# Correction write-back of the fused GNN layer: double-buffered z rows, completion semaphores split by parity, gather/add order on GpSimd, and how the later product tiles are spread over the turns

A Trainium2 kernel in raw Bass, reviewed for correctness before it was run.

## The reference

~~~python
import numpy as np
import jax
import jax.numpy as jnp
def _softmax(x, axis=-1):
    return jax.nn.softmax(x, axis=axis)
def _gelu(x):
    return jax.nn.gelu(x, approximate=True)
def _silu(x):
    return jax.nn.silu(x)
def _sigmoid(x):
    return jax.nn.sigmoid(x)
def _layernorm(x, axis=-1, eps=1e-05):
    m = jnp.mean(x, axis=axis, keepdims=True)
    v = jnp.var(x, axis=axis, keepdims=True)
    return (x - m) / jnp.sqrt(v + eps)
def _scatter_add(tgt, idx, src, axis=0):
    return tgt.at[idx].add(src)
def _segment_sum(src, seg, n):
    return jax.ops.segment_sum(src, seg, n)
kernel_name = 'mk_gnn_resnorm_d1_gnn_r32_ecaa13'
def setup_inputs(seed: int=0):
    np.random.seed(seed)
    _w = jnp.asarray
    def _rec_inputs():
        import jax
        import jax.numpy as jnp
        _gk = jax.random.key(seed)
        x = -7.329e-05 + 0.9999 * jax.random.normal(jax.random.fold_in(_gk, 1), (50000, 512), jnp.float32)
        _s = jax.random.randint(jax.random.fold_in(_gk, 2), (12500,), 0, 50000, jnp.int32)
        _d = jax.random.randint(jax.random.fold_in(_gk, 3), (12500,), 0, 50000, jnp.int32)
        _loop = jnp.arange(50000, dtype=jnp.int32)
        src = jnp.concatenate([_s, _d, _loop])
        dst = jnp.concatenate([_d, _s, _loop])
        _o = jnp.argsort(dst, stable=True)
        src = src[_o]
        dst = dst[_o]
        return (x, src, dst)
    x, src, dst = _rec_inputs()
    def _L0_gnn_setup():
        import jax, jax.numpy as jnp
        import numpy as np
        N = 3125
        E = 25000
        D_IN = 512
        D_OUT = 512
        EPS = 1e-05
        key = jax.random.key(seed)
        k = jax.random.split(key, 7)
        x = jax.random.normal(k[0], (N, D_IN), dtype=jnp.float32)
        edge_index = jax.random.randint(k[1], (2, E), 0, N, dtype=jnp.int64)
        W_l = jax.random.normal(k[2], (D_OUT, D_IN), dtype=jnp.float32) * 0.02
        b_l = jnp.zeros((D_OUT,), dtype=jnp.float32)
        W_r = jax.random.normal(k[3], (D_OUT, D_IN), dtype=jnp.float32) * 0.02
        gamma = jnp.ones((D_OUT,), dtype=jnp.float32)
        beta = jnp.zeros((D_OUT,), dtype=jnp.float32)
        return {'x': x, 'edge_index': edge_index, 'W_l': W_l, 'b_l': b_l, 'W_r': W_r, 'gamma': gamma, 'beta': beta}
    _L0_gnn_all = _L0_gnn_setup()
    _L0_gnn_in = {k: v for k, v in _L0_gnn_all.items() if k in ('W_l', 'b_l', 'W_r', 'gamma', 'beta')}
    del _L0_gnn_all
    return {'x': x, 'src': src, 'dst': dst, 'L0_gnn_W_l': _L0_gnn_in['W_l'], 'L0_gnn_b_l': _L0_gnn_in['b_l'], 'L0_gnn_W_r': _L0_gnn_in['W_r'], 'L0_gnn_gamma': _L0_gnn_in['gamma'], 'L0_gnn_beta': _L0_gnn_in['beta']}
def reference(x, src, dst, L0_gnn_W_l, L0_gnn_b_l, L0_gnn_W_r, L0_gnn_gamma, L0_gnn_beta):
    import jax
    import jax.numpy as jnp
    def _L0_gnn_ref(x, edge_index, W_l, b_l, W_r, gamma, beta):
        import jax, jax.numpy as jnp
        import numpy as np
        N = 3125
        E = 25000
        D_IN = 512
        D_OUT = 512
        EPS = 1e-05
        n = x.shape[0]
        src, dst = (edge_index[0], edge_index[1])
        summed = jax.ops.segment_sum(x[src], dst, num_segments=n)
        cnt = jax.ops.segment_sum(jnp.ones((src.shape[0],), x.dtype), dst, num_segments=n)
        aggr = summed / jnp.maximum(cnt, 1.0)[:, None]
        h = aggr @ W_l.T + b_l + x @ W_r.T
        mu = jnp.mean(h, axis=0)
        var = jnp.mean(jnp.square(h - mu), axis=0)
        h_norm = (h - mu) * jax.lax.rsqrt(var + EPS) * gamma + beta
        return jax.nn.relu(h_norm)
    edge_index = jnp.stack([src, dst])
    x = _layernorm(x + _L0_gnn_ref(x, edge_index, L0_gnn_W_l, L0_gnn_b_l, L0_gnn_W_r, L0_gnn_gamma, L0_gnn_beta), axis=-1)
    return x
_drawn_inputs = setup_inputs
def setup_inputs(seed=0):
    import zlib
    import numpy as np
    out = dict(_drawn_inputs(seed))
    spreads = {'L0_gnn_b_l': (0.0, 0.1), 'L0_gnn_gamma': (1.0, 0.2), 'L0_gnn_beta': (0.0, 0.1)}
    factors = {}
    for name, (base, spread) in spreads.items():
        noise = np.random.default_rng([zlib.crc32(name.encode()), seed]).standard_normal(out[name].shape)
        drawn = base * np.exp(spread * noise) if base else spread * noise
        out[name] = jnp.asarray(drawn.astype(out[name].dtype))
    for name, factor in factors.items():
        out[name] = (out[name] * factor).astype(out[name].dtype)
    return out
~~~

## The kernel before

This version passed the check below.

Parts that the change does not touch are left out, as marked.

~~~python
from contextlib import ExitStack
import concourse.bass as bass
from concourse import mybir
ALU = mybir.AluOpType
ACT = mybir.ActivationFunctionType
AX = mybir.AxisListType
F32 = mybir.dt.float32
F32R = mybir.dt.float32r
BF16 = mybir.dt.bfloat16
I32 = mybir.dt.int32
U32 = mybir.dt.uint32
P = 128
TG = 5
GR = TG * P
PW = 2 * P
WIN = 10
HW = (6, 7)
HOTS = sum(HW)
H1 = WIN - HW[1]
FRONT = 8
EARLY = 2
BEHIND = 1
REACH = 3
LAG = 3
EMPTY = 1 << 16
EPS = 1e-5
NB2 = 9
def largest_divisor(n, most):
    return max(k for k in range(1, most + 1) if n % k == 0)
def kernel_body(
    nc, x, xT_whole, xT_part, src, dst, wT_l, b_l, wT_r, gamma, beta, out
):
    N, D = x.shape
    E = src.shape[0]
    KC = D // P
    G = N // GR
    LAST = N - G * GR
    U = G
    TILES = -(-N // P)
    LAST_ROWS = N - (TILES - 1) * P
    EB = largest_divisor(E, P)
    NB = E // EB
    BP = largest_divisor(NB, P)
    BC = NB // BP
    HALF = WIN // 2 * U
    assert D == KC * P and KC * P == 512 and 0 < LAST <= P and N + 2 * P < EMPTY and HALF <= 512
    assert G % 2 == 0 and (G - FRONT) % 2 == 0 and WIN * EB >= PW and G > FRONT + 8 and NB2 < G - 2
    CW = D + 8
    sum_dram = nc.dram_tensor("sum_scratch", (N, CW), F32).ap()
    mean_dram = nc.dram_tensor("mean_scratch", (N, D), F32).ap()
    h_dram = nc.dram_tensor("h_scratch", (N + 2 * P, D), F32).ap()
# ... lines 52 to 63 left out
    with ExitStack() as ctx:
        def sem(name):
            return ctx.enter_context(nc.semaphore(name))
        def allocator(stack, side="left"):
            return lambda name, shape, dt: stack.enter_context(nc.sbuf_tensor(name, shape, dt, side=side))
        def ps(name):
            return ctx.enter_context(nc.psum_tensor(name, [P, 512], F32))
# ... lines 71 to 103 left out
        si = s1("si", [P, 4, 2], U32)
        wgt = s1("wgt", [P, 4, 2], F32)
        ndeg = s1("ndeg", [P, 4, 2], F32)
        zero = ExitStack()
# ... lines 108 to 141 left out
        right = ExitStack()
        sr = allocator(right, "right")
        acc1 = sr("acc1", [P, TG, D], F32)
        acc2 = sr("acc2", [P, TG, D], F32)
        hs = sr("hs", [P, 2, TG, D], F32)
        dT_hi = [sr(f"dT_hi{h}", [P, KC, P], F32R) for h in range(2)]
        dT_lo = [sr(f"dT_lo{h}", [P, KC, P], F32R) for h in range(2)]
        general = ExitStack()
        sg = allocator(general, "right")
        e_src = sg("e_src", [P, 1], U32)
        e_dst = sg("e_dst", [P, 1], U32)
        e_row = sg("e_row", [P, P], U32)
        e_dst_f = sg("e_dst_f", [P, 1], F32)
        e_row_f = sg("e_row_f", [P, P], F32)
        iota_0 = sg("iota_0", [P, P], F32)
        part_g = sg("part_g", [P, 1], F32)
        same = sg("same", [P, P], F32)
        earlier = sg("earlier", [P, P], F32)
        repeated = sg("repeated", [P, 1], F32)
        e_write = sg("e_write", [P, 1], U32)
        e_x = sg("e_x", [P, CW], F32)
        e_sum = sg("e_sum", [P, CW], F32)
        e_count = sg("e_count", [P, 1], F32)
        general.close()
        xn = sr("xn", [P, 2, D], F32)
        xf = sr("xf", [P, 2, 2, D], F32)
        xe = sr("xe", [P, D], F32)
        xe_hi = sr("xe_hi", [P, D], F32R)
        xe_lo = sr("xe_lo", [P, D], F32R)
        dd = sr("dd", [P, 2, D], F32)
        zz = sr("zz", [P, 2, D], F32)
        spread = sr("spread", [P, PW], F32R)
        hot = sr("hot", [P, HOTS, P], BF16)
        hotx = sr("hotx", [P, WIN, P], BF16)
        right.close()
        one.close()
        s2 = allocator(ctx)
        EARLY2, KEPT = 2, 6
        hx = s2("hx", [P, NB2, 2, TG, D], F32)
        places = (0, 1, 3, 4, 5, 6, 2, 7, 8)
        hb = [hx[:, i, 0] for i in places]
        xb = [hx[:, i, 1] for i in places]
        bn = [hb[NB2 - 1][:, i, :] for i in range(5)]
        sum2 = s2("sum2", [P, 4, 8], F32)
        ssq2 = s2("ssq2", [P, 4, 8], F32)
        nm2 = s2("nm2", [P, 4, 8], F32)
        sd2 = s2("sd2", [P, 4, 8], F32)
        rs2 = s2("rs2", [P, 4, 8], F32)
        nr2 = s2("nr2", [P, 4, 8], F32)
        pd = [ps("pd0"), ps("pd1")]
        pe_, px, pz, psl, p6, p7 = (ps(n) for n in ("pe", "px", "pz", "psl", "p6", "p7"))
        banks = [(pe_, px), (pz, psl), (p6, p7)]
        spread_to, turned = (pe_, p6), (px, p7)
        turn = [pe_, px, pz, psl, *pd]
        inverse = [p7[:, 8 * r:8 * r + 8] for r in range(4)]
        s_wl_in, s_wr_in, s_src, s_dst, s_vec = (sem(n) for n in (
# ... lines 198 to 201 left out
        s_tot, s_base, s_before, s_first, s_pick = (sem(n) for n in (
            "blocks_counted", "blocks_summed", "blocks_before", "first_blocks", "picks_ready"))
        s_cast, s_parts, s_win, s_got = (sem(n) for n in ("parts_cast", "parts_ready", "windows_picked", "windows_copied"))
        s_slot0, s_rank, s_member, s_xrank = (sem(n) for n in (
            "slots_marked", "slots_ranked", "extras_marked", "extras_ranked"))
        s_cov, s_covs, s_flag, s_clear = (sem(n) for n in (
            "edges_covered", "cover_summed", "left_over_ready", "sums_cleared"))
        s_xt = [sem(f"xT_loaded{b}") for b in range(2)]
        s_xh, s_xlp, s_xld = sem("x_hi_ready"), sem("x_lo_by_pool"), sem("x_lo_by_vector")
        s_dm, s_ev = sem("h_summed"), sem("h_copied")
        s_st = [sem(f"h_stored{b}") for b in range(2)]
        s_hot, s_slot, s_ct, s_idx, s_wgt = (sem(n) for n in (
            "one_hots_built", "slots_filled", "slots_copied", "indices_ready", "weights_ready"))
        s_is = sem("index_steps")
        s_gn = [sem(f"rows_gathered{h}") for h in range(2)]
        s_gf = [sem(f"neighbours_gathered{h}") for h in range(2)]
        s_ge = sem("extras_gathered")
        s_go = sem("gather_allowed")
        s_t, s_xeh, s_xel, s_spread = (sem(n) for n in (
            "differences_begun", "extras_hi", "extras_lo", "spread_ready"))
        s_e, s_d, s_x, s_dh, s_dl, s_z, s_ze = (sem(n) for n in (
            "extras_spread", "differences_ready", "differences_transposed", "dT_hi_ready", "dT_lo_ready",
            "z_summed", "z_copied"))
        s_sc = [sem(f"z_added{h}") for h in range(2)]
        s_sl = [sem(f"h_loaded{b}") for b in range(2)]
        s_sl_end = [sem(f"h_end_loaded{i}") for i in range(3)]
        s_a1, s_sq, s_a2 = sem("sums_taken"), sem("squares_ready"), sem("squares_taken")
        s_fz, s_fzd = sem("dump_cleared"), sem("dump_set")
        s_zero, s_zf, s_blk, s_sle, s_eq, s_er, s_sg, s_ss, s_sp, s_sa, s_scg = (sem(n) for n in (
            "zeros_ready", "general_sums_cleared", "block_free", "edges_loaded", "same_row_steps", "repeats_found",
            "sources_gathered", "sums_gathered", "block_summed", "sums_added", "sums_scattered"))
        s_ml, s_mc, s_mm, s_ms, s_mnext = (sem(n) for n in (
            "sums_loaded", "mean_steps", "means_ready", "means_stored", "means_written"))
        s_c = [sem(f"general_{n}") for n in ("loaded", "difference", "transposed", "hi", "lo", "product", "added",
                                             "stored", "squared", "taken")]
        s_done, s_bs, s_b1, s_b2, s_bnr = (sem(n) for n in (
            "phase_one_done", "columns_summed", "bn_vector", "bn_scalar", "bn_ready"))
        s_h2 = [sem(f"h2_loaded{i}") for i in range(NB2)]
        s_h2e = sem("h2_end_loaded")
        s_x2 = [sem(f"x2_loaded{i}") for i in range(NB2)]
        s_os = [sem(f"out_stored{i}") for i in range(NB2)]
        s_mul, s_add, s_y, s_nm, s_q2, s_sd, s_rs, s_oa, s_od, s_on = (sem(n) for n in (
            "scaled", "shifted", "y_ready", "mean_ready", "squares2_ready", "deviation_ready", "offset_ready",
            "normalised_by_act", "inverse_ready", "normalised_by_dve"))
        block = ctx.enter_context(nc.Block())
        def lo_by_dve(g):
            return KC * g - KC * FRONT + 1
        def turns():
            return range(-EARLY, G + LAG + 1)
        later = [(g, t) for g in range(FRONT, G + 1) for t in range(tiles_in(g))]
        def tiles_by(u):
            if u < 0:
                return TG * (u + EARLY + 1)
            return min(len(later), TG * EARLY - (TG * EARLY - len(later)) * (u + 1) // (U - REACH))
        def tiles_at(u):
            return later[tiles_by(u - 1):tiles_by(u)]
        def lows(u, places):
            return lambda place: [g + 1 for i, (later_by, at) in enumerate(places) if at == place
                                  for n, (g, t) in enumerate(tiles_at(u - later_by)) if n == i and t == 2 and g < G]
        def pair_at(u):
            return u if 0 <= u < U else None
        def sums_of(g):
            return h_out[:, g % 2] if isinstance(g, int) and G - 2 <= g < G else hs[:, g % 2]
        def read_back(g):
            return s_sl_end[g - G + 2] if isinstance(g, int) and g >= G - 2 else s_sl[g % 2]
        def sums_at(u):
            return u - LAG if 0 <= u - LAG <= G else None
        def fine(k):
            return k < 1 or k >= G - 1
        def pieces(k):
            return ((0, 2), (2, TG)) if k == G - 1 else ((0, tiles_in(k)),)
        def scales(k):
            return [(t, t + 1) for t in range(tiles_in(k))] if k < 2 or fine(k) else [(0, tiles_in(k))]
        def scaled(k, t):
            return sum(len(scales(j)) for j in range(k)) + 1 + [a <= t < b for a, b in scales(k)].index(True)
        def means(k, t):
            return sum(tiles_in(j) if fine(j) else 1 for j in range(k)) + 1 + (t if fine(k) else 0)
# ... lines 279 to 287 left out
        def _(sp):
# ... lines 289 to 295 left out
            load_xT(1)
            with nc.allow_non_contiguous_dma(reason="three short vectors, to each partition"):
                for m, v in enumerate((b_l, gamma, beta)):
                    sp.dma_start(vec_b[:, m], v.rearrange("(o f) -> o f", o=1).to_broadcast([P, D])).then_inc(s_vec, 16)
            sp.wait_ge(s_fz, 1)
            for h in range(2):
                sp.dma_start(h_dram[N + h * P:N + h * P + P, :], scale_b[:]).then_inc(s_fzd, 16)
            def after_group(g, b):
                if not isinstance(g, int) or g + 2 <= G:
                    sp.wait_ge(s_dm, TG * g + TG)
                    if isinstance(g, int) and g + 2 == G:
                        sp.dma_start(raw[:, b, :, 0:LAST], xT_part).then_inc(s_xt[b], 16)
                    else:
                        sp.dma_start(raw[:, b], xT_whole[g + 2]).then_inc(s_xt[b], 16)
                sp.wait_ge(s_ev, TG * g + tiles_in(g))
                sp.dma_start(group_of(h_dram, g), part_of(h_out[:, b], g)).then_inc(s_st[b], 16)
            for g in range(FRONT):
                after_group(g, g % 2)
            def load_sums(g):
                b = g % 2
                sp.wait_ge(s_st[b], stored(g))
                last = min(g + BEHIND, U - 1)
                for h in range(2):
                    sp.wait_ge(s_sc[h], 16 * (last + 1))
                if G - 2 <= g < G:
                    sp.wait_ge(s_st[0], stored(G))
                    sp.wait_ge(s_st[1], stored(G - 1))
                elif g >= 2:
                    sp.wait_ge(s_a2, g - 1 if g < G else G - 3)
                sp.dma_start(part_of(sums_of(g), g), group_of(h_dram, g)).then_inc(read_back(g), 16)
            def load2_h(k):
                i = k % NB2
                if k >= NB2:
                    sp.wait_ge(s_os[i], 16 * (k // NB2))
                for a, b in pieces(k):
                    sp.dma_start(piece(hb[i], k, a, b), piece_of(h_dram, k, a, b)).then_inc(s_h2[i] if a == 0 else s_h2e, 16)
            def load2_x(k):
                i = k % NB2
                sp.dma_start(part_of(xb[i], k), group_of(x, k)).then_inc(s_x2[i], 16)
            def load2(first, end):
                for k in range(first, end):
                    load2_h(k)
                    load2_x(k)
            sp.wait_ge(s_flag, 1)
            with sp.If(sp.value_load(left_over[0:1, 0:1], min_val=0, max_val=1) > 0):
                with sp.Fori(0, (G - FRONT) // 2 - 1) as q:
                    for b in range(2):
# ... lines 343 to 373 left out
                def correct(g):
                    sp.dma_start(part_of(hs[:, 0], g), group_of(mean_dram, g)).then_inc(s_c[0], 16)
                    sp.dma_start(part_of(hs[:, 1], g), group_of(x, g)).then_inc(s_c[0], 16)
                    sp.dma_start(part_of(h_out[:, 0], g), group_of(h_dram, g)).then_inc(s_c[0], 16)
                    sp.wait_ge(s_c[6], TG * g + tiles_in(g))
                    sp.dma_start(group_of(h_dram, g), part_of(h_out[:, 0], g)).then_inc(s_c[7], 16)
                    sp.wait_ge(s_c[7], 16 * g + 16)
                    sp.sem_inc(s_mnext, 1)
# ... lines 382 to 388 left out
            with sp.Else():
                for u in turns():
                    for g, t in tiles_at(u):
                        if t == tiles_in(g) - 1:
                            after_group(g, g % 2)
                    if sums_at(u + 1) is not None:
                        load_sums(sums_at(u + 1))
                    if u == U - 1:
# ... lines 397 to 422 left out
            for i in range(NB2):
                sp.wait_ge(s_os[i], 16 * sum(len(pieces(k)) for k in range(i, G + 1, NB2)))
        @block.tensor
        def _(pe):
# ... lines 427 to 538 left out
            def correction(u, h):
# ... lines 540 to 542 left out
                if 2 * u + h > 0:
                    pe.wait_ge(s_ze, 2 * u + h)
                times_wl(pz, P, h).then_inc(s_z, 1)
            def sum_columns(m, acc, tiles):
                for t in tiles:
# ... lines 548 to 550 left out
            with pe.If(pe.value_load(left_over[0:1, 0:1], min_val=0, max_val=1) > 0):
# ... lines 552 to 562 left out
                def correct(g, t):
# ... lines 564 to 572 left out
                    if t > 0 or not isinstance(g, int):
                        pe.wait_ge(s_c[6], TG * g + t)
                    times_wl(pz, n).then_inc(s_c[5], 1)
                pe.wait_ge(s_wll, KC)
                with pe.Fori(0, G) as g:
# ... lines 578 to 585 left out
            with pe.Else():
                for u in turns():
                    a, tiles = pair_at(u), tiles_at(u)
                    def plain(i):
                        for g, t in tiles[i:i + 1]:
                            product(g, g % 2, t)
                    if a is not None:
                        spread_extras(a, 0)
                    plain(0)
                    if a is not None:
                        spread_extras(a, 1)
                    plain(1)
                    if a is not None:
                        transpose_difference(a, 0)
                    plain(2)
                    if a is not None:
                        transpose_difference(a, 1)
                    if len(tiles) == TG:
                        plain(3)
                    if a is not None:
                        correction(a, 0)
                    plain(3 if len(tiles) < TG else 4)
                    if u + 2 < U:
                        fill_slots(u + 2)
                    if a is not None:
                        correction(a, 1)
                pe.wait_ge(s_a1, G)
# ... lines 613 to 620 left out
        def _(act):
            def x_high(g, b, kc):
                n = LAST if isinstance(g, int) and g == G else GR
                if kc == 0:
                    act.wait_ge(s_xt[b], 8 * (g - b) + 16)
                    if not isinstance(g, int) or g >= 2:
                        act.wait_ge(s_dm, TG * g - TG)
                act.activation(x_hi[:, b, kc, 0:n], raw[:, b, kc, 0:n], ACT.Copy).then_inc(s_xh, 1)
            def copy_h(g, b, t):
                n = rows_in(g)
                act.wait_ge(s_dm, TG * g + t + 1)
                if t == 0 and (not isinstance(g, int) or g >= 2):
                    act.wait_ge(s_st[b], 8 * (g - b))
                act.activation(h_out[0:n, b, t, :], pd[(b + t) % 2][0:n, :], ACT.Copy).then_inc(s_ev, 1)
            def copy_window(a):
                if a == 0:
                    act.wait_ge(s_cast, 1)
                act.wait_ge(s_win, 2 * a + 2)
                for j in range(2):
                    act.activation(got[0:EB, a, j * WIN // 2:(j + 1) * WIN // 2, :].rearrange("p w u -> p (w u)"),
                                   banks[a % 3][j][0:EB, 0:HALF], ACT.Copy).then_inc(s_got, 1)
            act.dma_start(src_i[:, :, 0:EB], src.rearrange("(c b p) -> b c p", b=BP, p=EB)).then_inc(s_src, 16)
            wide, block = EB + 2, BP * EB
# ... lines 644 to 653 left out
            for kc in range(KC):
                act.wait_ge(s_wc, kc + 1)
                act.activation(wc["hi"][:, kc, :], w_raw[:, 1, kc, :], ACT.Copy).then_inc(s_wch, 1)
            for kc in range(KC):
                x_high(1, 1, kc)
            between = {(2, 3): range(7)}
            for g in range(FRONT):
                for t in range(TG):
                    copy_h(g, g % 2, t)
                    if g >= 1 and t < KC:
                        x_high(g + 1, (g + 1) % 2, t)
                    if g == 0 and t < KC:
                        act.activation(wl["hi"][:, t, :], w_raw[:, 0, t, :], ACT.Copy).then_inc(s_wlh, 1)
                    for a in between.get((g, t), ()):
                        copy_window(a)
            def extras_high(u):
                act.wait_ge(s_ge, 16 * u + 16)
                if u > 0:
                    act.wait_ge(s_e, 2 * u)
                act.activation(xe_hi[:], xe[:], ACT.Copy).then_inc(s_xeh, 1)
            def difference_high(u, h):
                act.wait_ge(s_x, 2 * u + h + 1)
                if u > 0:
                    act.wait_ge(s_z, 2 * u + h - 1)
                act.activation(dT_hi[h][:].rearrange("p c r -> p (c r)"), turned[h][:], ACT.Copy).then_inc(s_dh, 1)
            def copy_z(u, h):
                act.wait_ge(s_z, 2 * u + h + 1)
                act.wait_ge(s_wgt, u + 1)
                if u > 0:
                    act.wait_ge(s_sc[h], 16 * u)
                act.activation(zz[:, h, :], pz[:], ACT.Copy, scale=wgt[:, u % 4, h:h + 1]).then_inc(s_ze, 1)
            def square(g, t):
                n = rows_in(g)
                if t == 0:
                    act.wait_ge(s_a1, g + 1)
                act.activation(sums_of(g)[0:n, t, :], sums_of(g)[0:n, t, :], ACT.Square).then_inc(s_sq, 1)
            act.wait_ge(s_flag, 1)
            with act.If(act.value_load(left_over[0:1, 0:1], min_val=0, max_val=1) > 0):
                with act.Fori(0, (G - FRONT) // 2 - 1) as q:
                    for b in range(2):
                        for t in range(TG):
                            copy_h(2 * q + (FRONT + b), b, t)
                            if t < KC:
                                x_high(2 * q + (FRONT + b + 1), 1 - b, t)
                for g in range(G - 2, G + 1):
                    for t in range(tiles_in(g)):
                        copy_h(g, g % 2, t)
                        if t < KC and g < G:
                            x_high(g + 1, (g + 1) % 2, t)
                def correct(g):
                    for t in range(tiles_in(g)):
                        n = rows_in(g)
                        act.wait_ge(s_c[2], TG * g + t + 1)
                        if t > 0 or not isinstance(g, int):
                            act.wait_ge(s_c[5], TG * g + t)
                        act.activation(dT_hi[0][:, :, 0:n], px[:].rearrange("p (c r) -> p c r", c=KC)[:, :, 0:n],
                                       ACT.Copy).then_inc(s_c[3], 1)
                    act.wait_ge(s_c[6], TG * g + tiles_in(g))
                    act.activation(part_of(hs[:, 1], g), part_of(h_out[:, 0], g), ACT.Square).then_inc(s_c[8], 1)
# ... lines 713 to 715 left out
            with act.Else():
                for u in turns():
                    a, s, sp_ = pair_at(u), sums_at(u), sums_at(u - 1)
                    tiles = tiles_at(u)
                    def plain(ts):
                        for g, t in ts:
                            copy_h(g, g % 2, t)
                            if t in (1, 2) and g < G:
                                for kc in (2 * t - 2, 2 * t - 1):
                                    x_high(g + 1, (g + 1) % 2, kc)
                    if pair_at(u - 1) is not None:
                        copy_z(u - 1, 1)
                    if sp_ is not None:
                        for t in range(3, tiles_in(sp_)):
                            square(sp_, t)
                    plain(tiles[0:2])
                    if a is not None:
                        difference_high(a, 0)
                    plain(tiles[2:3])
                    if a is not None:
                        difference_high(a, 1)
                    plain(tiles[3:4])
                    if pair_at(u + 1) is not None:
                        extras_high(u + 1)
                    if a is not None:
                        copy_z(a, 0)
                    plain(tiles[4:])
                    if s is not None:
                        for t in range(min(3, tiles_in(s))):
                            square(s, t)
            act.wait_ge(s_bs, 1)
            act.activation(bn[1], pd[0][:], ACT.Square, scale=1.0 / N).then_inc(s_b2, 1)
            act.wait_ge(s_b1, 2)
            act.activation(bn[3], bn[2], ACT.Sqrt, bias=eps_c[:]).then_inc(s_b2, 1)
            def means2(k, a, b):
                n, r = rows_in(k), k % 4
                act.wait_ge(s_y, TG * k + b)
                act.activation(nm2[0:n, r, a:b], sum2[0:n, r, a:b], ACT.Copy, scale=-1.0 / D).then_inc(s_nm, 1)
            def squares2(k):
                i, n = k % NB2, rows_in(k)
# ... lines 756 to 764 left out
                act.activation(sd2[0:n, k % 4, 0:tiles_in(k)], ssq2[0:n, k % 4, 0:tiles_in(k)], ACT.Sqrt,
                               bias=eps_c[0:n], scale=1.0 / D).then_inc(s_sd, 1)
            def normalise(k):
                i, n = k % NB2, rows_in(k)
                act.wait_ge(s_rs, k + 1)
                for t in range(tiles_in(k)):
                    act.activation(hb[i][0:n, t, :], xb[i][0:n, t, :], ACT.Identity, bias=nr2[0:n, k % 4, t:t + 1],
                                   scale=rs2[0:n, k % 4, t:t + 1]).then_inc(s_oa, 1)
            for k in range(G + 2):
                if k <= G:
# ... lines 775 to 780 left out
        def _(dve):
# ... lines 782 to 865 left out
            link(dve.tensor_scalar(vc, va, -float(GR * BEHIND), None, ALU.is_ge))
            link(dve.scalar_tensor_tensor(vc, va, float(GR * REACH), vc, ALU.is_lt, ALU.mult))
            link(dve.tensor_tensor(va, active, loop, ALU.add))
            dve.tensor_tensor(vc, va, vc, ALU.mult)
# ... lines 870 to 905 left out
            link(dve.tensor_reduce(cov[a, 1:2], vb, AX.XY, ALU.max))
            link(dve.tensor_scalar(cov[a, 1:2], cov[a, 1:2], float(P), None, ALU.is_gt))
            dve.tensor_tensor(cov[a, 0:1], cov[a, 0:1], cov[a, 1:2], ALU.subtract).then_inc(s_cov, 1)
            dve.wait_ge(s_covs, 1)
            link(dve.tensor_scalar(left_f[0:1, :], p6[0:1, 0:1], -1.0, float(E + N), ALU.mult, ALU.add))
            dve.tensor_scalar(left_over[0:1, :], left_f[0:1, :], 0.5, None, ALU.is_gt).then_inc(s_flag, 1)
            dve.memset(psl[:], 0.0).then_inc(s_ct, 1)
            def x_low(g, b, kc):
                n = LAST if isinstance(g, int) and g == G else GR
                dve.wait_ge(s_xh, KC * g + kc + 1)
                dve.tensor_tensor(x_lo[:, b, kc, 0:n], raw[:, b, kc, 0:n], x_hi[:, b, kc, 0:n].bitcast(F32),
                                  ALU.subtract).then_inc(s_xld, 1)
            def one_hots(u):
                if u > 0:
                    dve.wait_ge(s_slot, u)
                dve.tensor_tensor(hot[a], iota_b[a].unsqueeze(1).to_broadcast([EB, HOTS, P]),
                                  rel[a, u].unsqueeze(2).to_broadcast([EB, HOTS, P]), ALU.is_equal)
                dve.tensor_tensor(hotx[a], iota1_b[a].unsqueeze(1).to_broadcast([EB, WIN, P]),
                                  xr[a, u].unsqueeze(2).to_broadcast([EB, WIN, P]), ALU.is_equal).then_inc(s_hot, 1)
            def indices(u):
                k = u % 4
                if u >= 4:
                    for h in range(2):
                        dve.wait_ge(s_sc[h], 16 * (u - 3))
                dve.wait_ge(s_slot, u + 1)
                dve.tensor_copy(ct[:, k, :], psl[:, 0:24]).then_inc(s_ct, 1)
                dve.wait_ge(s_ct, u + 2)
                view = ct[:, k, :].rearrange("p (a b) -> p a b", b=8)
                dve.scalar_tensor_tensor(idxf[:], view[:, :, 0:2], 256.0, view[:, :, 2:4], ALU.mult, ALU.add)
                dve.tensor_scalar(ndeg[:, k, :], view[:, 0:2, 4], -1.0, None, ALU.mult)
                link(dve.tensor_tensor(cnt[:], view[:, 0:2, 4], view[:, 0:2, 5], ALU.add), s_is)
                dve.tensor_scalar(gi[:, k, :], idxf[:].rearrange("p a b -> p (a b)"), float(EMPTY), None, ALU.add)
                dve.scalar_tensor_tensor(si[:, k, :], idxf[:, 0:2, 0], float(EMPTY), dump[:], ALU.add, ALU.min).then_inc(s_idx, 1)
                link(dve.tensor_scalar(cmax[:], cnt[:], 1.0, None, ALU.max), s_is)
                link(dve.reciprocal(inv[:], cmax[:]), s_is)
                dve.scalar_tensor_tensor(wgt[:, k, :], cnt[:], 1.0, inv[:], ALU.min, ALU.mult).then_inc(s_wgt, 1)
            def begin(u, h):
                dve.wait_ge(s_gn[h], 16 * u + 16)
                dve.wait_ge(s_gf[h], 16 * u + 16)
                dve.wait_ge(s_wgt, u + 1)
                b = u % 2
                dve.scalar_tensor_tensor(xf[:, b, h, :], xn[:, h, :], ndeg[:, u % 4, h:h + 1], xf[:, b, h, :],
                                         ALU.mult, ALU.add).then_inc(s_t, 1)
            def extras_low(u):
                dve.wait_ge(s_xeh, u + 1)
                dve.tensor_tensor(xe_lo[:], xe[:], xe_hi[:].bitcast(F32), ALU.subtract).then_inc(s_xel, 1)
                if u > 0:
# ... lines 953 to 980 left out
            with dve.If(dve.value_load(left_over[0:1, 0:1], min_val=0, max_val=1) > 0):
# ... lines 982 to 1018 left out
                def correct(g):
# ... lines 1020 to 1023 left out
                    for t in range(tiles):
# ... lines 1025 to 1027 left out
                        dve.wait_ge(s_c[5], TG * g + t + 1)
                        dve.tensor_tensor(h_out[0:m, 0, t, :], pz[0:m, :], h_out[0:m, 0, t, :], ALU.add).then_inc(s_c[6], 1)
                    dve.wait_ge(s_c[6], TG * g + tiles)
                    dve.tensor_tensor(acc1[0:m, 0:tiles], acc1[0:m, 0:tiles], h_out[0:m, 0, 0:tiles], ALU.add)
# ... lines 1032 to 1038 left out
            with dve.Else():
                for u in turns():
                    p = pair_at(u)
                    low = lows(u, ((0, 1), (0, 2), (0, 3), (0, 4), (1, 0)))
                    def x_lows(place):
                        for g in low(place):
                            for kc in range(KC):
                                x_low(g, g % 2, kc)
                    if p is not None:
                        difference(p, 0)
                    x_lows(0)
                    if 0 <= u + 2 < U:
                        one_hots(u + 2)
                    if p is not None:
                        difference(p, 1)
                    x_lows(1)
                    if u < U and sums_at(u - 1) is not None:
                        take_squares(sums_at(u - 1))
                    if p is not None:
                        difference_low(p, 0)
                    x_lows(2)
                    if p is not None:
                        difference_low(p, 1)
                    x_lows(3)
                    if sums_at(u) is not None:
                        take_sums(sums_at(u))
                    if u >= U:
                        take_squares(sums_at(u - 1))
                    if pair_at(u + 1) is not None:
                        extras_low(u + 1)
                        begin(u + 1, 0)
# ... lines 1070 to 1091 left out
            def shift(k, t):
                i, n, m = k % NB2, rows_in(k), TG * k + t
                dve.wait_ge(s_mul, scaled(k, t))
                if m >= len(turn):
                    dve.wait_ge(s_y, m - len(turn) + 1)
                dve.tensor_tensor(turn[m % len(turn)][0:n, :], hb[i][0:n, t, :], p6[0:n, :], ALU.add).then_inc(s_add, 1)
            def sum_y(k, t):
                i, n, m = k % NB2, rows_in(k), TG * k + t
                dve.wait_ge(s_add, m + 1)
                dve.scalar_tensor_tensor(xb[i][0:n, t, :], turn[m % len(turn)][0:n, :], 0.0, xb[i][0:n, t, :],
                                         ALU.max, ALU.add, accum_out=sum2[0:n, k % 4, t:t + 1]).then_inc(s_y, 1)
            def invert(k):
# ... lines 1104 to 1134 left out
        def _(pool):
# ... lines 1136 to 1174 left out
            def indexed(out, table, of, index, scatter=False):
                by = bass.IndirectOffsetOnAxis(ap=index, axis=0)
                return pool.indirect_dma_start(out=table if scatter else out, out_offset=by if scatter else None,
                                               in_=out if scatter else table, in_offset=None if scatter else by,
                                               bounds_check=of - 1, oob_is_err=False)
            with pool.If(left > 0):
# ... lines 1181 to 1191 left out
                    indexed(e_sum[0:EB, :], sum_dram[:, :], N, e_write[0:EB, :], scatter=True).then_inc(s_scg, 16)
                    pool.wait_ge(s_scg, 16 * n + 16)
                    pool.sem_inc(s_blk, 1)
            with pool.Else():
                pool.memset(xn[:], 0.0)
                pool.memset(xf[:], 0.0)
                pool.memset(xe[:], 0.0).then_inc(s_clear, 1)
                pool.wait_ge(s_clear, 2)
                def gather(u, h):
                    k, b = u % 4, u % 2
                    if h == 0:
                        pool.wait_ge(s_idx, u + 1)
                        if u >= 1:
                            pool.wait_ge(s_xel, u)
                        indexed(xe[:], x[:, :], N, gi[:, k, 4:5]).then_inc(s_ge, 16)
                    if u >= 1:
                        pool.wait_ge(s_t, 2 * u - 1 + h)
                    if u >= 2:
                        pool.wait_ge(s_d, 2 * u - 3 + h)
                    indexed(xn[:, h, :], x[:, :], N, gi[:, k, 2 * h:2 * h + 1]).then_inc(s_gn[h], 16)
                    indexed(xf[:, b, h, :], x[:, :], N, gi[:, k, 2 * h + 1:2 * h + 2]).then_inc(s_gf[h], 16)
                def add_z(u, h):
                    pool.wait_ge(s_ze, 2 * u + h + 1)
                    if u == 0 and h == 0:
                        pool.wait_ge(s_fzd, 32)
                    if h == 0:
                        for g in (u + REACH - 2, u + REACH - 1):
                            g = min(g, G if g % 2 == G % 2 else G - 1)
                            pool.wait_ge(s_st[g % 2], stored(g))
                    by = bass.IndirectOffsetOnAxis(ap=si[:, u % 4, h:h + 1], axis=0)
                    pool.indirect_dma_start(out=h_dram[:, :], out_offset=by, in_=zz[:, h, :], in_offset=None,
                                            bounds_check=N + 2 * P - 1, oob_is_err=True,
                                            compute_op=ALU.add).then_inc(s_sc[h], 16)
                for u in turns():
                    p = pair_at(u)
                    if pair_at(u - 1) is not None:
                        add_z(u - 1, 1)
                    if pair_at(u + 1) is not None:
                        gather(u + 1, 0)
                    if pair_at(u + 1) is not None:
                        gather(u + 1, 1)
                    if p is not None:
                        add_z(p, 0)
            pool.wait_ge(s_bnr, 1)
            for k in range(G + 1):
                i, n = k % NB2, rows_in(k)
                for j, (a, b) in enumerate(scales(k)):
                    pool.wait_ge(s_h2[i], 16 * (k // NB2) + 16)
                    if any(0 < p[0] < b for p in pieces(k)):
                        pool.wait_ge(s_h2e, 16)
                    pool.tensor_tensor(hb[i][0:n, a:b], hb[i][0:n, a:b],
                                       scale_b[0:n].unsqueeze(1).to_broadcast([n, b - a, D]), ALU.mult).then_inc(s_mul, 1)
def kernel(**inputs):
    import numpy as np
    import concourse.bacc as bacc
    from concourse.bass_utils import run_bass_kernel_spmd
    x = inputs["x"]
    n, d = x.shape
    whole = n // GR * GR
    arrays = {
        "x": x,
        "xT_whole": x[:whole].reshape(n // GR, P, TG, d // P, P).transpose(0, 4, 3, 2, 1),
        "xT_part": x[whole:].reshape(n - whole, d // P, P).transpose(2, 1, 0),
        "src": inputs["src"],
# ... lines 1256 to 1265 left out
    args = [nc.dram_tensor(name, a.shape, mybir.dt.from_np(a.dtype), kind="ExternalInput").ap()
            for name, a in arrays.items()]
    out = nc.dram_tensor("out", x.shape, F32, kind="ExternalOutput").ap()
# ... lines 1269 to 1271 left out
~~~

## The change

The change takes the latency of the accumulating row scatter off ScalarE's path. `zz` gets a second buffer, so a scaled correction can be copied out of PSUM while the previous one is still being added into `h_scratch`, and the completion semaphores are split by parity of the pair. GpSimd now issues the next pair's gathers before the pending add, and itself holds each add until the previous add of the same half has landed. Four product tiles are held back to the turn `U - REACH`, so that TensorE still has plain work there.

~~~diff
--- before.py
+++ after.py
@@ -21,8 +21,9 @@
 EARLY = 2
 BEHIND = 1
 REACH = 3
 LAG = 3
+HELD = 4
 EMPTY = 1 << 16
 EPS = 1e-5
 NB2 = 9
 def largest_divisor(n, most):
@@ -168,9 +169,9 @@
         xe = sr("xe", [P, D], F32)
         xe_hi = sr("xe_hi", [P, D], F32R)
         xe_lo = sr("xe_lo", [P, D], F32R)
         dd = sr("dd", [P, 2, D], F32)
-        zz = sr("zz", [P, 2, D], F32)
+        zz = sr("zz", [P, 2, 2, D], F32)
         spread = sr("spread", [P, PW], F32R)
         hot = sr("hot", [P, HOTS, P], BF16)
         hotx = sr("hotx", [P, WIN, P], BF16)
         right.close()
@@ -221,9 +222,9 @@
             "differences_begun", "extras_hi", "extras_lo", "spread_ready"))
         s_e, s_d, s_x, s_dh, s_dl, s_z, s_ze = (sem(n) for n in (
             "extras_spread", "differences_ready", "differences_transposed", "dT_hi_ready", "dT_lo_ready",
             "z_summed", "z_copied"))
-        s_sc = [sem(f"z_added{h}") for h in range(2)]
+        s_sc = [[sem(f"z_added{h}_{b}") for b in range(2)] for h in range(2)]
         s_sl = [sem(f"h_loaded{b}") for b in range(2)]
         s_sl_end = [sem(f"h_end_loaded{i}") for i in range(3)]
         s_a1, s_sq, s_a2 = sem("sums_taken"), sem("squares_ready"), sem("squares_taken")
         s_fz, s_fzd = sem("dump_cleared"), sem("dump_set")
@@ -251,9 +252,11 @@
         later = [(g, t) for g in range(FRONT, G + 1) for t in range(tiles_in(g))]
         def tiles_by(u):
             if u < 0:
                 return TG * (u + EARLY + 1)
-            return min(len(later), TG * EARLY - (TG * EARLY - len(later)) * (u + 1) // (U - REACH))
+            if u >= U - REACH:
+                return len(later)
+            return TG * EARLY + (len(later) - HELD - TG * EARLY) * (u + 1) // (U - REACH)
         def tiles_at(u):
             return later[tiles_by(u - 1):tiles_by(u)]
         def lows(u, places):
             return lambda place: [g + 1 for i, (later_by, at) in enumerate(places) if at == place
@@ -315,9 +318,10 @@
                 b = g % 2
                 sp.wait_ge(s_st[b], stored(g))
                 last = min(g + BEHIND, U - 1)
                 for h in range(2):
-                    sp.wait_ge(s_sc[h], 16 * (last + 1))
+                    for v in (last - 1, last):
+                        sp.wait_ge(s_sc[h][v % 2], 16 * (v // 2) + 16)
                 if G - 2 <= g < G:
                     sp.wait_ge(s_st[0], stored(G))
                     sp.wait_ge(s_st[1], stored(G - 1))
                 elif g >= 2:
@@ -678,11 +682,11 @@
                 act.activation(dT_hi[h][:].rearrange("p c r -> p (c r)"), turned[h][:], ACT.Copy).then_inc(s_dh, 1)
             def copy_z(u, h):
                 act.wait_ge(s_z, 2 * u + h + 1)
                 act.wait_ge(s_wgt, u + 1)
-                if u > 0:
-                    act.wait_ge(s_sc[h], 16 * u)
-                act.activation(zz[:, h, :], pz[:], ACT.Copy, scale=wgt[:, u % 4, h:h + 1]).then_inc(s_ze, 1)
+                if u > 1:
+                    act.wait_ge(s_sc[h][u % 2], 16 * (u // 2))
+                act.activation(zz[:, u % 2, h, :], pz[:], ACT.Copy, scale=wgt[:, u % 4, h:h + 1]).then_inc(s_ze, 1)
             def square(g, t):
                 n = rows_in(g)
                 if t == 0:
                     act.wait_ge(s_a1, g + 1)
@@ -925,9 +929,9 @@
             def indices(u):
                 k = u % 4
                 if u >= 4:
                     for h in range(2):
-                        dve.wait_ge(s_sc[h], 16 * (u - 3))
+                        dve.wait_ge(s_sc[h][u % 2], 16 * (u // 2) - 16)
                 dve.wait_ge(s_slot, u + 1)
                 dve.tensor_copy(ct[:, k, :], psl[:, 0:24]).then_inc(s_ct, 1)
                 dve.wait_ge(s_ct, u + 2)
                 view = ct[:, k, :].rearrange("p (a b) -> p a b", b=8)
@@ -1211,26 +1215,27 @@
                     indexed(xn[:, h, :], x[:, :], N, gi[:, k, 2 * h:2 * h + 1]).then_inc(s_gn[h], 16)
                     indexed(xf[:, b, h, :], x[:, :], N, gi[:, k, 2 * h + 1:2 * h + 2]).then_inc(s_gf[h], 16)
                 def add_z(u, h):
                     pool.wait_ge(s_ze, 2 * u + h + 1)
+                    if u > 0:
+                        pool.wait_ge(s_sc[h][(u - 1) % 2], 16 * ((u - 1) // 2) + 16)
                     if u == 0 and h == 0:
                         pool.wait_ge(s_fzd, 32)
                     if h == 0:
                         for g in (u + REACH - 2, u + REACH - 1):
                             g = min(g, G if g % 2 == G % 2 else G - 1)
                             pool.wait_ge(s_st[g % 2], stored(g))
                     by = bass.IndirectOffsetOnAxis(ap=si[:, u % 4, h:h + 1], axis=0)
-                    pool.indirect_dma_start(out=h_dram[:, :], out_offset=by, in_=zz[:, h, :], in_offset=None,
+                    pool.indirect_dma_start(out=h_dram[:, :], out_offset=by, in_=zz[:, u % 2, h, :], in_offset=None,
                                             bounds_check=N + 2 * P - 1, oob_is_err=True,
-                                            compute_op=ALU.add).then_inc(s_sc[h], 16)
+                                            compute_op=ALU.add).then_inc(s_sc[h][u % 2], 16)
                 for u in turns():
                     p = pair_at(u)
+                    if pair_at(u + 1) is not None:
+                        gather(u + 1, 0)
+                        gather(u + 1, 1)
                     if pair_at(u - 1) is not None:
                         add_z(u - 1, 1)
-                    if pair_at(u + 1) is not None:
-                        gather(u + 1, 0)
-                    if pair_at(u + 1) is not None:
-                        gather(u + 1, 1)
                     if p is not None:
                         add_z(p, 0)
             pool.wait_ge(s_bnr, 1)
             for k in range(G + 1):
~~~

## The check

The check is the build for the chip, then a run in the instruction-level simulator with its race detector on. The run must end, and the outputs must be finite and agree with the reference within bounds. The ways it can end:

A. it passes
B. a data race: two accesses to the same memory (SBUF, PSUM or DRAM) that nothing orders, a PSUM bank conflict among them
C. a semaphore race: a wait that different increments can meet, or an increment or clear that is not ordered with a wait and can change what the wait sees
D. deadlock or hang: instructions wait on each other for ever, whether the build finds the cycle, the simulator stops, or the run times out
E. NaN or inf turns up in an output or on the way
F. wrong values: finite, but they differ from the reference by more than the check allows
G. a read of memory that was never written or still holds another tile's data, or an access out of bounds
H. the build refuses the kernel: no space, an operand or instruction that the hardware rules do not allow, or a check of the builder such as low-precision accumulation
I. the chip stops the program with an error

## The review, before the run

Sizes: N = 50000, so G = U = 78 and LAST = 80. `later` holds 70·5 + 1 = 351 tiles, and the turns run from -2 to 81.

**`zz` reuse.** `copy_z(u,h)` on ScalarE writes `zz[:, u % 2, h, :]`, which the DMA of `add_z(u-2,h)` read. The wait is `s_sc[h][u % 2] >= 16 * (u // 2)`. For u = 2 that is 16 (add 0 landed), for u = 3 it is 16 on the odd semaphore (add 1), for u = 4 it is 32. Safe.

**Order between adds.** Empty slots of every pair land in the same dump rows per half, so adds of one half must be serial. ScalarE's old wait gave that. Now `pool.wait_ge(s_sc[h][(u - 1) % 2], 16 * ((u - 1) // 2) + 16)` gives it: u = 1 waits for 16 on even, u = 2 for 16 on odd, u = 3 for 32 on even. The two halves have their own dump rows, and real rows have one slot each. Adds of the two halves of one pair were already unordered in the version that passed.

**Semaphore values.** An add for u is issued only after u-1 landed, and u-1 only after u-2. Each of the four semaphores therefore has at most one DMA in flight, and no wait can be met by a mixture. Each parity ends at 39·16 = 624; the largest wait, in `load_sums` with last = 77, is 16·38 + 16 = 624 on both. `last - 1` is never negative, since last ≥ 1.

**Index ring.** `indices(u)` reuses slot `u % 4`, and must wait for add u-4. `16 * (u // 2) - 16` gives 16, 16, 32 for u = 4, 5, 6, which is right. `si` and `wgt` are covered.

**Gathers moved ahead.** `gather(u+1)` keeps its waits on `s_idx`, `s_xel`, `s_t` and `s_d`, so `xe`, `xn` and `xf` stay protected. These need VectorE work through turn u-1. Of GpSimd's adds, the `indices(u+1)` it needs waits only for `add_z(u-3)`, issued by GpSimd turn u-2. `add_z(u-1,1)`, now behind the gathers, is needed by SP in turn u, after that turn's stores, and by later turns on the other engines. No cycle.

**Tile schedule.** `tiles_by(-1)` = 10, and then it is 10 + floor(337(u+1)/75). Turns hold 4 or 5 tiles; `tiles_by(74)` = 347 and turn 75 takes the last four: (77,2), (77,3), (77,4), (78,0). `add_z(u,0)` needs group u+2 stored, thus 5(u-5) tiles done. At u = 72, 73, 74, 75 the counts are 338 ≥ 335, 342 ≥ 340, 347 ≥ 345 and 351 ≥ 350.

From u = 70 to 75 the needed group finishes within turn u itself. SP runs `after_group` before `load_sums` in that turn, so the store does not wait on the add. The finishing tile is at position 0 to 2, and ScalarE copies it before `copy_z(u,0)`.

**Last group's input.** In turn 74, `x_high(78)` waits for the raw load that `after_group(76)` issues in SP's same turn. SP gets there after `load_sums(71)`, which needs add 72 from GpSimd turn 73. In turn 75, (77,2) at position 0 puts `x_low(78)` at place 1, before `difference_low`. TensorE uses it at `plain(3)`, after `correction(75,0)`. This closes.

**Phase two.** The branch at `u == U - 1` is turn 77, still after the last tile in turn 75. `load_sums(76)` waits for both parities through 77 before later aliasing loads.

**Numerics.** The values and the single add per row are unchanged.

**Least trusted place.** `zz = sr("zz", [P, 2, 2, D], F32)` costs 4 KiB more per partition and moves `spread`, `hot` and `hotx` down. Most left-side allocations are not shown, so neither the fit nor the overlap with the closed `zero` buffers or the `hx` slots can be computed. The shown writers (ScalarE for `zz`, VectorE for the one-hots) come after the index chain, which makes a new alias race unlikely. The visible uses of `s_sc` and `zz` are all converted.

Chances: A 83%, B 5%, C 1%, D 4%, E 0.5%, F 1%, G 0.5%, H 4.5%, I 0.5%.

Forecast: A

## The result

The version passed the check. It also gave the right result on a Trainium2 chip.

## An earlier try

An earlier version of this change failed with a semaphore race:

~~~text
SemaphoreRace: Pool (I-25511) increments semaphore 165:z_added1 from 32 to 48 and is not ordered after SP (I-313)'s wait for it >= 32, which can be met by Pool (I-25480) (incremented it to 32) and also by this update: on hardware the wait may pass after either.
~~~

From that version to this one:

~~~diff
--- before.py
+++ after.py
@@ -217,19 +217,19 @@
         s_gn = [sem(f"rows_gathered{h}") for h in range(2)]
         s_gf = [sem(f"neighbours_gathered{h}") for h in range(2)]
         s_ge = sem("extras_gathered")
         s_go = sem("gather_allowed")
         s_t, s_xeh, s_xel, s_spread = (sem(n) for n in (
             "differences_begun", "extras_hi", "extras_lo", "spread_ready"))
         s_e, s_d, s_x, s_dh, s_dl, s_z, s_ze = (sem(n) for n in (
             "extras_spread", "differences_ready", "differences_transposed", "dT_hi_ready", "dT_lo_ready",
             "z_summed", "z_copied"))
-        s_sc = [sem(f"z_added{h}") for h in range(2)]
+        s_sc = [[sem(f"z_added{h}_{b}") for b in range(2)] for h in range(2)]
         s_sl = [sem(f"h_loaded{b}") for b in range(2)]
         s_sl_end = [sem(f"h_end_loaded{i}") for i in range(3)]
         s_a1, s_sq, s_a2 = sem("sums_taken"), sem("squares_ready"), sem("squares_taken")
         s_fz, s_fzd = sem("dump_cleared"), sem("dump_set")
         s_zero, s_zf, s_blk, s_sle, s_eq, s_er, s_sg, s_ss, s_sp, s_sa, s_scg = (sem(n) for n in (
             "zeros_ready", "general_sums_cleared", "block_free", "edges_loaded", "same_row_steps", "repeats_found",
             "sources_gathered", "sums_gathered", "block_summed", "sums_added", "sums_scattered"))
         s_ml, s_mc, s_mm, s_ms, s_mnext = (sem(n) for n in (
             "sums_loaded", "mean_steps", "means_ready", "means_stored", "means_written"))
@@ -313,19 +313,20 @@
                 sp.wait_ge(s_ev, TG * g + tiles_in(g))
                 sp.dma_start(group_of(h_dram, g), part_of(h_out[:, b], g)).then_inc(s_st[b], 16)
             for g in range(FRONT):
                 after_group(g, g % 2)
             def load_sums(g):
                 b = g % 2
                 sp.wait_ge(s_st[b], stored(g))
                 last = min(g + BEHIND, U - 1)
                 for h in range(2):
-                    sp.wait_ge(s_sc[h], 16 * (last + 1))
+                    for v in (last - 1, last):
+                        sp.wait_ge(s_sc[h][v % 2], 16 * (v // 2) + 16)
                 if G - 2 <= g < G:
                     sp.wait_ge(s_st[0], stored(G))
                     sp.wait_ge(s_st[1], stored(G - 1))
                 elif g >= 2:
                     sp.wait_ge(s_a2, g - 1 if g < G else G - 3)
                 sp.dma_start(part_of(sums_of(g), g), group_of(h_dram, g)).then_inc(read_back(g), 16)
             def load2_h(k):
                 i = k % NB2
                 if k >= NB2:
@@ -677,19 +678,19 @@
             def difference_high(u, h):
                 act.wait_ge(s_x, 2 * u + h + 1)
                 if u > 0:
                     act.wait_ge(s_z, 2 * u + h - 1)
                 act.activation(dT_hi[h][:].rearrange("p c r -> p (c r)"), turned[h][:], ACT.Copy).then_inc(s_dh, 1)
             def copy_z(u, h):
                 act.wait_ge(s_z, 2 * u + h + 1)
                 act.wait_ge(s_wgt, u + 1)
                 if u > 1:
-                    act.wait_ge(s_sc[h], 16 * (u - 1))
+                    act.wait_ge(s_sc[h][u % 2], 16 * (u // 2))
                 act.activation(zz[:, u % 2, h, :], pz[:], ACT.Copy, scale=wgt[:, u % 4, h:h + 1]).then_inc(s_ze, 1)
             def square(g, t):
                 n = rows_in(g)
                 if t == 0:
                     act.wait_ge(s_a1, g + 1)
                 act.activation(sums_of(g)[0:n, t, :], sums_of(g)[0:n, t, :], ACT.Square).then_inc(s_sq, 1)
             act.wait_ge(s_flag, 1)
             with act.If(act.value_load(left_over[0:1, 0:1], min_val=0, max_val=1) > 0):
                 with act.Fori(0, (G - FRONT) // 2 - 1) as q:
@@ -923,19 +924,19 @@
                     dve.wait_ge(s_slot, u)
                 dve.tensor_tensor(hot[a], iota_b[a].unsqueeze(1).to_broadcast([EB, HOTS, P]),
                                   rel[a, u].unsqueeze(2).to_broadcast([EB, HOTS, P]), ALU.is_equal)
                 dve.tensor_tensor(hotx[a], iota1_b[a].unsqueeze(1).to_broadcast([EB, WIN, P]),
                                   xr[a, u].unsqueeze(2).to_broadcast([EB, WIN, P]), ALU.is_equal).then_inc(s_hot, 1)
             def indices(u):
                 k = u % 4
                 if u >= 4:
                     for h in range(2):
-                        dve.wait_ge(s_sc[h], 16 * (u - 3))
+                        dve.wait_ge(s_sc[h][u % 2], 16 * (u // 2) - 16)
                 dve.wait_ge(s_slot, u + 1)
                 dve.tensor_copy(ct[:, k, :], psl[:, 0:24]).then_inc(s_ct, 1)
                 dve.wait_ge(s_ct, u + 2)
                 view = ct[:, k, :].rearrange("p (a b) -> p a b", b=8)
                 dve.scalar_tensor_tensor(idxf[:], view[:, :, 0:2], 256.0, view[:, :, 2:4], ALU.mult, ALU.add)
                 dve.tensor_scalar(ndeg[:, k, :], view[:, 0:2, 4], -1.0, None, ALU.mult)
                 link(dve.tensor_tensor(cnt[:], view[:, 0:2, 4], view[:, 0:2, 5], ALU.add), s_is)
                 dve.tensor_scalar(gi[:, k, :], idxf[:].rearrange("p a b -> p (a b)"), float(EMPTY), None, ALU.add)
                 dve.scalar_tensor_tensor(si[:, k, :], idxf[:, 0:2, 0], float(EMPTY), dump[:], ALU.add, ALU.min).then_inc(s_idx, 1)
@@ -1209,28 +1210,30 @@
                         indexed(xe[:], x[:, :], N, gi[:, k, 4:5]).then_inc(s_ge, 16)
                     if u >= 1:
                         pool.wait_ge(s_t, 2 * u - 1 + h)
                     if u >= 2:
                         pool.wait_ge(s_d, 2 * u - 3 + h)
                     indexed(xn[:, h, :], x[:, :], N, gi[:, k, 2 * h:2 * h + 1]).then_inc(s_gn[h], 16)
                     indexed(xf[:, b, h, :], x[:, :], N, gi[:, k, 2 * h + 1:2 * h + 2]).then_inc(s_gf[h], 16)
                 def add_z(u, h):
                     pool.wait_ge(s_ze, 2 * u + h + 1)
+                    if u > 0:
+                        pool.wait_ge(s_sc[h][(u - 1) % 2], 16 * ((u - 1) // 2) + 16)
                     if u == 0 and h == 0:
                         pool.wait_ge(s_fzd, 32)
                     if h == 0:
                         for g in (u + REACH - 2, u + REACH - 1):
                             g = min(g, G if g % 2 == G % 2 else G - 1)
                             pool.wait_ge(s_st[g % 2], stored(g))
                     by = bass.IndirectOffsetOnAxis(ap=si[:, u % 4, h:h + 1], axis=0)
                     pool.indirect_dma_start(out=h_dram[:, :], out_offset=by, in_=zz[:, u % 2, h, :], in_offset=None,
                                             bounds_check=N + 2 * P - 1, oob_is_err=True,
-                                            compute_op=ALU.add).then_inc(s_sc[h], 16)
+                                            compute_op=ALU.add).then_inc(s_sc[h][u % 2], 16)
                 for u in turns():
                     p = pair_at(u)
                     if pair_at(u + 1) is not None:
                         gather(u + 1, 0)
                         gather(u + 1, 1)
                     if pair_at(u - 1) is not None:
                         add_z(u - 1, 1)
                     if p is not None:
                         add_z(p, 0)
~~~

## Which parts matter

Each of these was run through the same check:

- the change without its part at lines 1215 to 1232 (from `if u == 0 and h == 0:`) of the kernel before: was refused by the build ("AssertionError: indirect_dma_start: the in_ AP [[2048, 128], [512, 2], [1, 512]] is on the non-indexed side and has 3 dims, but the non-indexed side may have at most two, [partitions, one contiguous run]. For a deeper pattern TRN2 leaves rows unwritten or writes the wrong cells. Merge the free dims (for example `t[:].rearrange("p a b -> p (a b)")`), drop a size-1 dim, or issue one indirect DMA per run. /   line 1273, in kernel: kernel_body(nc, *args, out) /   line 1138, in kernel_body: @")

## Why

**Semaphore counts.** The earlier try decides the main point. It already had two `zz` slots and one `s_sc[h]` per half, with ScalarE waiting only for `16 * (u - 1)`. `add_z` had no wait on the previous add, so two adds of one half could be in flight on one semaphore.

The tool named `z_added1` going from 32 to 48 against SP's wait for 32. At 16 per add, 32 is the count after add 1 and 48 after add 2. SP's wait for 32 is `load_sums(0)`, where `last` is 1. Early increments of add 2 could fill the count before add 1 had fully landed.

The passing version made two changes here.

- `add_z` waits with `pool.wait_ge(s_sc[h][(u - 1) % 2], 16 * ((u - 1) // 2) + 16)`: 16 on even for u = 1, 16 on odd for u = 2, 32 on even for u = 3. Adds of one half are then serial.
- The increments go to `s_sc[h][u % 2]`, so add u shares a semaphore only with adds of its own half and parity. ScalarE's wait already puts add u-2 before `copy_z(u, h)`.

By the code, either change alone seems to remove the ambiguity in the report. Neither was run alone.

**Other waits.** Each converted wait names the intended add.

- `copy_z` waits for `16 * (u // 2)`: 16 on even at u = 2 (add 0), 16 on odd at u = 3 (add 1). That is the last reader of the slot. One increment more would wait for add u, which itself waits on `s_ze` from this copy, and the kernel would hang (not run).
- `indices` waits for `16 * (u // 2) - 16`: 16, 16, 32 at u = 4, 5, 6. These are adds 0, 1, 2, the last users of slot `u % 4`.
- `load_sums` waits on both parities. Since adds of one half are serial, the wait for `last` already implies `last - 1`.

**Shape.** The run without the part from line 1215 was refused: `in_=zz[:, h, :]` on the four-dimensional `zz` gives [[2048, 128], [512, 2], [1, 512]], three dims on the non-indexed side. `zz[:, u % 2, h, :]` leaves one row of D per partition. That run stopped in the build, so it says nothing about the Pool wait or the new gather order.

**Gathers first.** In Pool turn u, `gather(u + 1, h)` now precedes `add_z(u - 1, 1)`. Its waits are unchanged. `s_xel`, `s_t` and `s_d` need extras, begins and differences that VectorE does by turn u-1, as far as the lines shown go; the call of `begin` for half 1 is left out. `indices(u + 1)` waits for add u-3, whose second half is issued in Pool turn u-2. The run ended, so no cycle arose.

**Tile schedule.** The last four tiles fall in turn 75. `add_z(u, 0)` needs group u+2 stored for u up to 76, which is 5(u-5) tiles for u up to 75. The schedule gives 338, 342, 347 and 351 at u = 72 to 75, against 335, 340, 345 and 350.

**Placement.** `zz` grows by 4 KiB per partition and shifts what follows it. The build accepted this, and the race detector found no conflict.

**Not settled.** The definition of `dump` and the placement of rows into slots are left out. Whether consecutive adds of one half share rows, and so need serial order for the data and not only for the counts, does not follow from the lines shown. The earlier try's report shows Pool's adds executing in the `Else` branch; nothing shown exercises the `If` branch.

## On a chip

The chip run gave the right result for the inputs it was given. One right result does not show that accumulating DMAs may overlap on the same bytes: the Trainium skill's "DMA: Bandwidth & Descriptors" says a write that lands between an accumulate's read and its write is lost. Here adds of one half are kept apart by the code's own Pool wait; adds of different halves are not, and that they touch different rows is not shown.

## The review in hindsight

The forecast was right. The deciding step was the count under "Semaphore values": an add for u is issued only after u-1 landed, so "Each of the four semaphores therefore has at most one DMA in flight". That is the very property the earlier try lacked when it failed, and the review drew it from the Pool wait with numbers for u = 1 to 3.

One step claims more than the code shows. "Empty slots of every pair land in the same dump rows per half" and "real rows have one slot each" are stated as facts. The visible lines give only two blocks of P rows past N and a `min` with `dump`, whose values are left out. For the adds of one half and for the two adds of one pair the forecast did not hang on it, because the adds of one half are serial in any case and the two adds of one pair were unordered in the version that passed.

Keeping 4.5% for H over the placement of `zz` was fair, since most left-side allocations are left out.

## What to carry to other kernels

When a buffer gets a second slot so that two DMAs may be in flight, check the completion semaphore as well as the buffer: one shared counter can be met by early increments of the later DMA. The skill page on DMA asks for one semaphore per in-flight slot. Recompute every wait on the split semaphore, on every engine, with the first few trip numbers, and name the transfer each one means. When a tile gains a dimension, look again at every slice handed to an indirect DMA, because the builder refuses a third dim on the non-indexed side.
